# A change to a kernel

A Trainium2 kernel in Tile. Each change is traced through the code before it is run; then its result is given, and at the end why.

## The kernel

This version passes the check below. Parts that the changes do not touch are left out, as marked.

~~~python
import math
from contextlib import ExitStack
import concourse.bass as bass
import concourse.tile as tile
from concourse import mybir
from concourse.masks import make_identity
from concourse._compat import with_exitstack
F32 = mybir.dt.float32
BF16 = mybir.dt.bfloat16
I32 = mybir.dt.int32
AF = mybir.ActivationFunctionType
ALU = mybir.AluOpType
P = 128
EPS = 1e-5
NEG = -(2.0**53)
ALPHA = 0.2
@with_exitstack
def general_path(
    ctx: ExitStack,
    tc: tile.TileContext,
    x: bass.AP,
    adj: bass.AP,
# ... lines 23 to 37 left out
):
    nc = tc.nc
    B, N, D = x.shape
    DFF = W1.shape[1]
    H, HD = 8, D // 8
    SLOT = 64
    NT = N // P
    NPAIR = H // 2
    DC = D // P
    FC = DFF // P
    QW = 512
    NQH = N // QW
    TPH = QW // P
    SCALE = 1.0 / math.sqrt(HD)
    const = ctx.enter_context(tc.tile_pool(name="const", bufs=1))
    xp = ctx.enter_context(tc.tile_pool(name="xp", bufs=2))
    adjp = ctx.enter_context(tc.tile_pool(name="adjp", bufs=2))
    mqp = ctx.enter_context(tc.tile_pool(name="mqp", bufs=NT + 2))
    mkp = ctx.enter_context(tc.tile_pool(name="mkp", bufs=NT))
    bigp = ctx.enter_context(tc.tile_pool(name="bigp", bufs=3))
    midp = ctx.enter_context(tc.tile_pool(name="midp", bufs=5))
    rowp = ctx.enter_context(tc.tile_pool(name="rowp", bufs=5))
    tmpp = ctx.enter_context(tc.tile_pool(name="tmpp", bufs=2))
    smallp = ctx.enter_context(tc.tile_pool(name="smallp", bufs=3))
    psc = ctx.enter_context(tc.tile_pool(name="psc", bufs=3, space=bass.MemoryType.PSUM))
    psm = ctx.enter_context(tc.tile_pool(name="psm", bufs=2, space=bass.MemoryType.PSUM))
    def sc_tile(name):
        return psc.tile([P, 2, QW], F32, tag="sc", name=name)
    def ps_tile(shape, name, dtype=F32):
        return psm.tile(shape, dtype, tag="ps", name=name)
    def load_x():
        xt = xp.tile([P, NT, D], F32, tag="x", name=f"x_{b}")
        nc.sync.dma_start(xt, x[bass.ds(bi, 1)].rearrange("o (t p) d -> p (o t) d", p=P))
        return xt
    def load_mask(t):
        a = adjp.tile([P, N], I32, tag="adj", name=f"adj_{b}_{t}")
        nc.sync.dma_start(a, adj[bass.ds(bi, 1), t * P : (t + 1) * P, :].rearrange("o p k -> p (o k)"))
        m = mqp.tile([P, N], BF16, tag="mq", name=f"mq_{b}_{t}")
        nc.vector.tensor_scalar(m, a, 0.0, NEG, op0=ALU.is_le, op1=ALU.mult)
        return m
    ident = const.tile([P, P], F32, name="ident")
    make_identity(nc, ident)
    identb = const.tile([P, P], BF16, name="identb")
    nc.vector.tensor_copy(identb, ident)
    mhalf = const.tile([P, NT], F32, name="mhalf")
    nc.gpsimd.memset(mhalf, -0.5)
    def broadcast_row(src, name):
        t = const.tile([P, D], F32, name=name)
        nc.scalar.dma_start(t, bass.AP(tensor=src.tensor, offset=src.offset, ap=[[0, P], [1, D]]))
        return t
    def columns(src, n, name):
        t = const.tile([P, n], F32, name=name)
        nc.scalar.dma_start(t, bass.AP(tensor=src.tensor, offset=src.offset, ap=[[1, P], [P, n]]))
        return t
    def weight(src, name):
        k, n = src.shape
        t = const.tile([P, k // P, n], F32, name=name)
        nc.scalar.dma_start(t, src.rearrange("(c p) n -> p c n", p=P))
        return t
# ... lines 97 to 110 left out
    def norm_stats(src, nt, name):
        st = smallp.tile([P, nt, nc.vector.BN_STATS_DIM], F32, tag="st", name=f"st_{name}")
        mv = smallp.tile([P, nt, nc.vector.BN_AGGR_DIM], F32, tag="mv", name=f"mv_{name}")
        for t in range(nt):
            nc.vector.bn_stats(st[:, t, :], src[:, t, :])
            nc.vector.bn_aggr(mv[:, t, :], st[:, t, :])
        ve = smallp.tile([P, nt], F32, tag="ve", name=f"ve_{name}")
        nc.vector.tensor_scalar_add(ve, mv[:, :, 1], EPS)
        rs = smallp.tile([P, nt], F32, tag="rs", name=f"rs_{name}")
        nc.gpsimd.tensor_tensor(rs, ve, mhalf[:, :nt], op=ALU.pow)
        return mv, rs
    def normalize(dst, src, mv, rs, t):
        nc.vector.tensor_scalar(
            dst, src, mv[:, t, 0:1], rs[:, t : t + 1], op0=ALU.subtract, op1=ALU.mult
        )
    b = 0
    with tc.For_i(0, B, 1) as bi:
        xt = load_x()
        mq = [load_mask(t) for t in range(NT)]
        mv, rs = norm_stats(xt, NT, f"a{b}")
        h = midp.tile([P, NT, D], F32, tag="mid", name=f"h_{b}")
# ... lines 132 to 134 left out
        va = bigp.tile([P, NT, H, SLOT], F32, tag="big", name=f"va_{b}")
        nc.gpsimd.memset(va[:, :, :, HD:], 0.0)
        nc.gpsimd.memset(va[:, :, :, HD : HD + 1], 1.0)
        mv, rs = norm_stats(h, NT, f"b{b}")
        kT = bigp.tile([P, NPAIR, N], F32, tag="big", name=f"kT_{b}")
        for t in range(NT):
            nrm = tmpp.tile([P, D], F32, tag="w1", bufs=4, name=f"nrm_{b}_{t}")
# ... lines 142 to 154 left out
        qT = bigp.tile([P, NPAIR, N], F32, tag="big", name=f"qT_{b}")
        for t in range(NT):
            mx = smallp.tile([P, H], F32, tag="mx", name=f"mx_{b}_{t}")
# ... lines 158 to 181 left out
            bad = smallp.tile([P, H], F32, tag="bad", name=f"bad_{b}_{t}")
            nc.vector.tensor_scalar(bad, mx, 1.0e23, 0.0, op0=ALU.mult, op1=ALU.mult)
            qa = tmpp.tile([P, H, SLOT], F32, tag="w2", name=f"qa_{b}_{t}")
# ... lines 185 to 191 left out
            nc.scalar.copy(qT[:, :, t * P : (t + 1) * P], pt)
        mk = []
        for kt in range(NT):
            pt = ps_tile([P, NT, P], f"ptm_{b}_{kt}", BF16)
            for t in range(NT):
                nc.tensor.transpose(pt[:, t, :], mq[t][:, kt * P : (kt + 1) * P], identb)
            m = mkp.tile([P, N], BF16, tag="mk", name=f"mk_{b}_{kt}")
            nc.scalar.copy(m, pt.rearrange("p t q -> p (t q)"))
            mk.append(m)
        def scores(pr, qh, kt):
            sc = sc_tile(f"s2_{b}_{pr}_{qh}_{kt}")
            qs = slice(qh * QW, (qh + 1) * QW)
            for j in range(2):
                nc.tensor.matmul(sc[:, j, :], identb, mk[kt][:, qs], start=True, stop=False)
            for j in range(2):
                r = j * SLOT
                nc.tensor.matmul(
                    sc[:, j, :],
                    kT[r : r + HD + 1, pr, kt * P : (kt + 1) * P],
                    qT[r : r + HD + 1, pr, qs],
                    start=False,
                    stop=True,
                )
            e = rowp.tile([P, 2, QW], F32, tag="row", name=f"e_{b}_{pr}_{qh}_{kt}")
            nc.scalar.activation(e, sc, AF.Exp, scale=SCALE)
            return e
        o_ps = {}
        def weigh(pr, qh, kt, e):
            if kt == 0:
                o_ps[pr, qh] = ps_tile([P, QW], f"o_{b}_{pr}_{qh}")
            o = o_ps[pr, qh]
            for j in range(2):
                nc.tensor.matmul(
                    o[j * SLOT : (j + 1) * SLOT, :],
                    va[:, kt, 2 * pr + j, :],
                    e[:, j, :],
                    start=(kt == 0),
                    stop=(kt == NT - 1),
                )
            if kt < NT - 1:
                return
            os = tmpp.tile([P, QW], F32, tag="w2", name=f"os_{b}_{pr}_{qh}")
            nc.vector.tensor_copy(os, o)
            pt = ps_tile([P, TPH, 2, SLOT], f"pto_{b}_{pr}_{qh}")
            for t in range(TPH):
                nc.tensor.transpose(
                    pt[:, t].rearrange("p j s -> p (j s)"), os[:, t * P : (t + 1) * P], ident
                )
            rl = smallp.tile([P, TPH, 2], F32, tag="rl", name=f"rl_{b}_{pr}_{qh}")
            nc.vector.reciprocal(rl, pt[:, :, :, HD])
            ot = tmpp.tile([P, TPH, 2, HD], F32, tag="w1", bufs=4, name=f"ot_{b}_{pr}_{qh}")
            nc.vector.tensor_mul(
                ot, pt[:, :, :, :HD], rl.unsqueeze(3).to_broadcast([P, TPH, 2, HD])
            )
            hs = h[:, qh * TPH : (qh + 1) * TPH, pr * 2 * HD : (pr + 1) * 2 * HD]
            nc.gpsimd.tensor_add(hs, hs, ot.rearrange("p t j d -> p t (j d)"))
        units = [(pr, qh, kt) for pr in range(NPAIR) for qh in range(NQH) for kt in range(NT)]
        before = None
        for u in units:
            e = scores(*u)
            if before is not None:
                weigh(*before)
            before = (*u, e)
        weigh(*before)
        mv, rs = norm_stats(h, NT, f"c{b}")
        for qh in range(NQH):
            y = rowp.tile([P, TPH, D], F32, tag="row", name=f"y_{b}_{qh}")
            yT = midp.tile([P, DC, QW], F32, tag="mid", name=f"yT_{b}_{qh}")
            for t in range(TPH):
                normalize(y[:, t, :], h[:, qh * TPH + t, :], mv, rs, qh * TPH + t)
            for dc in range(DC):
                pt = ps_tile([P, TPH, P], f"pty_{b}_{qh}_{dc}")
                for t in range(TPH):
                    nc.tensor.transpose(pt[:, t, :], y[:, t, dc * P : (dc + 1) * P], ident)
                nc.vector.tensor_scalar(
# ... lines 267 to 270 left out
                    op0=ALU.mult,
                    op1=ALU.add,
                )
            for t in range(qh * TPH, (qh + 1) * TPH):
                nc.gpsimd.tensor_add(h[:, t, :], h[:, t, :], b2r)
                nc.gpsimd.tensor_add(xt[:, t, :], xt[:, t, :], h[:, t, :])
            hid = bigp.tile([P, FC, QW], F32, tag="big", name=f"hid_{b}_{qh}")
            for f0 in range(0, FC, 2):
# ... lines 279 to 291 left out
            for t in range(TPH):
                po = ps_tile([P, D], f"po_{b}_{qh}_{t}")
                for f in range(FC):
                    nc.tensor.matmul(
# ... lines 296 to 300 left out
                    )
                xs = xt[:, qh * TPH + t, :]
                nc.vector.tensor_add(xs, po, xs)
        mv, rs = norm_stats(xt, NT, f"d{b}")
        fT = midp.tile([P, DC, N], F32, tag="mid", name=f"fT_{b}")
        for qh in range(NQH):
            ft = rowp.tile([P, TPH, D], F32, tag="row", name=f"ft_{b}_{qh}")
            for t in range(TPH):
                normalize(ft[:, t, :], xt[:, qh * TPH + t, :], mv, rs, qh * TPH + t)
            for dc in range(DC):
                pt = ps_tile([P, TPH, P], f"ptf_{b}_{qh}_{dc}")
                for t in range(TPH):
                    nc.tensor.transpose(pt[:, t, :], ft[:, t, dc * P : (dc + 1) * P], ident)
                nc.scalar.activation(
                    fT[:, dc, qh * QW : (qh + 1) * QW], pt.rearrange("p t q -> p (t q)"), AF.Relu
                )
        hT = midp.tile([P, DC, N], F32, tag="mid", name=f"hT_{b}")
        tT = midp.tile([P, DC, N], F32, tag="mid", name=f"tT_{b}")
        def project(dst, wt, src, name, bias=None):
            for oc in range(DC):
                pp = sc_tile(f"{name}_{b}_{oc}")
                for dc in range(DC):
                    for qh in range(NQH):
                        nc.tensor.matmul(
                            pp[:, qh, :],
# ... lines 326 to 330 left out
                pf = pp.rearrange("p c q -> p (c q)")
                if bias is None:
                    nc.scalar.copy(dst[:, oc, :], pf)
                else:
                    nc.vector.tensor_scalar_add(dst[:, oc, :], pf, bias[:, oc : oc + 1])
        project(hT, wl, fT, "phT")
        project(tT, wa, hT, "ptT", a1c)
        pay = ps_tile([P, NT], f"pay_{b}")
        for t in range(NT):
            for dc in range(DC):
# ... lines 341 to 347 left out
        ay = smallp.tile([P, NT], F32, tag="ay", name=f"ay_{b}")
        nc.vector.tensor_copy(ay, pay)
        gw = midp.tile([P, NT, D], F32, tag="mid", name=f"gw_{b}")
        for t0 in range(0, NT, 2):
            pg = ps_tile([P, 2, D], f"pg_{b}_{t0}")
            for t in range(t0, t0 + 2):
                for dc in range(DC):
                    nc.tensor.matmul(
                        pg[:, t - t0, :],
                        fT[:, dc, t * P : (t + 1) * P],
                        wo2[:, dc, :],
                        start=(dc == 0),
                        stop=(dc == DC - 1),
                    )
            nc.vector.tensor_copy(gw[:, t0 : t0 + 2, :], pg)
        def logits(t):
            lp = sc_tile(f"lg_{b}_{t}")
            for dc in range(DC):
                for c in range(NQH):
                    nc.tensor.matmul(
                        lp[:, c, :],
                        tT[:, dc, t * P : (t + 1) * P],
                        hT[:, dc, c * QW : (c + 1) * QW],
                        start=(dc == 0),
                        stop=(dc == DC - 1),
                    )
            e = rowp.tile([P, N], F32, tag="row", name=f"e1_{b}_{t}")
            nc.scalar.activation(
                e, lp.rearrange("p c k -> p (c k)"), AF.Identity, bias=ay[:, t : t + 1]
            )
            m1 = smallp.tile([P, 3], F32, tag="m1", name=f"m1_{b}_{t}")
            nc.vector.tensor_tensor_reduce(
                e, e, mq[t], 1.0, -3.0e38, op0=ALU.add, op1=ALU.max, accum_out=m1[:, 0:1]
            )
            nc.vector.scalar_tensor_tensor(e, e, ALPHA, e, op0=ALU.mult, op1=ALU.max)
            nc.vector.scalar_tensor_tensor(
                m1[:, 1:2], m1[:, 0:1], ALPHA, m1[:, 0:1], op0=ALU.mult, op1=ALU.max
            )
            nc.vector.tensor_scalar_mul(m1[:, 2:3], m1[:, 1:2], -1.0)
            l1 = smallp.tile([P, 2], F32, tag="l1", name=f"l1_{b}_{t}")
            nc.scalar.activation(e, e, AF.Exp, bias=m1[:, 2:3], accum_out=l1[:, 0:1])
            nc.vector.reciprocal(l1[:, 1:2], l1[:, 0:1])
            return e, l1
        def attend(t, e, l1):
            pt = sc_tile(f"ptp_{b}_{t}").rearrange("p c (k q) -> p (c k) q", q=P)
            for kt in range(NT):
                nc.tensor.transpose(pt[:, kt, :], e[:, kt * P : (kt + 1) * P], ident)
            pT = rowp.tile([P, NT, P], F32, tag="row", name=f"pT_{b}_{t}")
            nc.scalar.copy(pT[:, : NT // 2], pt[:, : NT // 2])
            nc.vector.tensor_copy(pT[:, NT // 2 :], pt[:, NT // 2 :])
            pf = ps_tile([P, D], f"pf_{b}_{t}")
            for dc in range(DC):
                nc.tensor.matmul(
                    pf,
                    fT[:, dc, t * P : (t + 1) * P],
                    wo1[:, dc, :],
                    start=(dc == 0),
                    stop=(dc == DC - 1),
                )
            z = tmpp.tile([P, D], F32, tag="w1", bufs=4, name=f"z_{b}_{t}")
            nc.scalar.copy(z, pf)
            pa = ps_tile([P, D], f"pa_{b}_{t}")
            for kt in range(NT):
                nc.tensor.matmul(
                    pa, pT[:, kt, :], gw[:, kt, :], start=(kt == 0), stop=(kt == NT - 1)
                )
            nc.vector.scalar_tensor_tensor(z, pa, l1[:, 1:2], z, op0=ALU.mult, op1=ALU.add)
            en = tmpp.tile([P, D], F32, tag="w1", bufs=4, name=f"en_{b}_{t}")
            nc.vector.tensor_scalar_min(en, z, 0.0)
            nc.scalar.activation(en, en, AF.Exp)
            nc.vector.tensor_scalar_add(en, en, -1.0)
            nc.vector.scalar_tensor_tensor(z, z, 0.0, en, op0=ALU.max, op1=ALU.add)
            nc.gpsimd.tensor_add(z, z, xt[:, t, :])
            nc.sync.dma_start(out[bass.ds(bi, 1), t * P : (t + 1) * P, :].rearrange("o p d -> p (o d)"), z)
        before = None
        for t in range(NT):
            e, l1 = logits(t)
            if before is not None:
                attend(*before)
            before = (t, e, l1)
        attend(*before)
@with_exitstack
def fast_path(
    ctx: ExitStack,
    tc: tile.TileContext,
    x: bass.AP,
    adj: bass.AP,
    gamma1: bass.AP,
    beta1: bass.AP,
# ... lines 437 to 449 left out
):
    nc = tc.nc
    B, N, D = x.shape
    DFF = W1.shape[1]
    H, HD = 8, D // 8
    GH = 4
    NG = H // GH
    NT = N // P
    DC = D // P
    FC = DFF // P
    QW = 512
    NQH = N // QW
    TPH = QW // P
    CW = 256
    NCH = N // CW
    TPC = CW // P
    SCALE = 1.0 / math.sqrt(HD)
    pool = lambda name, bufs, **kw: ctx.enter_context(tc.tile_pool(name=name, bufs=bufs, **kw))
    const = pool("const", 1)
    xap = pool("xap", 2)
    xbp = pool("xbp", NT + 2)
    adjp = pool("adjp", 2)
    mqp = pool("mqp", 2 * NT)
    mkp = pool("mkp", 2 * NT)
    hp = pool("hp", 2)
    vp = pool("vp", 1)
    midp = pool("midp", 3)
    ep = pool("ep", 4)
    lp1 = pool("lp1", 2)
    tmpp = pool("tmpp", 2)
    smallp = pool("smallp", 3)
    psc = pool("psc", 2, space=bass.MemoryType.PSUM)
    pso = pool("pso", 1, space=bass.MemoryType.PSUM)
    psm = pool("psm", 2, space=bass.MemoryType.PSUM)
    def ps_tile(shape, name, dtype=F32):
        return psm.tile(shape, dtype, tag="ps", name=name)
    def load_mask(b, t):
        m = mqp.tile([P, N], BF16, tag="mq", name=f"mq_{b}_{t}")
        for c in range(0, N, QW):
            a = adjp.tile([P, QW], I32, tag="adj", name=f"adj_{b}_{t}_{c}")
            nc.sync.dma_start(a, adj[b, t * P : (t + 1) * P, c : c + QW])
            nc.vector.tensor_scalar(m[:, c : c + QW], a, 0.0, NEG, op0=ALU.is_le, op1=ALU.mult)
        return m
    masks = {}
    def load_masks(b):
        masks[b] = []
        for t in range(NT):
            masks[b].append(load_mask(b, t))
            yield 0.0
    ident = const.tile([P, P], F32, name="ident")
    make_identity(nc, ident)
    identb = const.tile([P, P], BF16, name="identb")
    nc.vector.tensor_copy(identb, ident)
    ones = const.tile([P, HD], F32, name="ones")
    nc.gpsimd.memset(ones, 1.0)
    mhalf = const.tile([P, NT], F32, name="mhalf")
    nc.gpsimd.memset(mhalf, -0.5)
    def broadcast_row(src, name):
        t = const.tile([P, D], F32, name=name)
        nc.scalar.dma_start(t, bass.AP(tensor=src.tensor, offset=src.offset, ap=[[0, P], [1, D]]))
        return t
    def columns(src, n, name):
        t = const.tile([P, n], F32, name=name)
        nc.scalar.dma_start(t, bass.AP(tensor=src.tensor, offset=src.offset, ap=[[1, P], [P, n]]))
        return t
    def weight(src, name, pad=0):
        k, n = src.shape
        t = const.tile([P, k // P, n + pad], F32, name=name)
        nc.scalar.dma_start(t[:, :, :n], src.rearrange("(c p) n -> p c n", p=P))
        return t
# ... lines 520 to 531 left out
    wm = const.tile([P, DC, D], F32, name="wm")
    w_a1 = const.tile([P, DC], F32, name="w_a1")
    def staged(src, name):
        t = ep.tile([P, DC, D], F32, tag="e", name=name)
        nc.scalar.dma_start(t, src.rearrange("(c p) n -> p c n", p=P))
        return t
    def transposed(src, name):
        dst = ep.tile([P, DC, D], F32, tag="e", name=name)
        for oc in range(DC):
            pt = ps_tile([P, DC, P], f"p_{name}_{oc}")
            for ic in range(DC):
                nc.tensor.transpose(pt[:, ic, :], src[:, ic, oc * P : (oc + 1) * P], ident)
            nc.vector.tensor_copy(dst[:, oc, :], pt.rearrange("p c q -> p (c q)"))
        return dst
    def product(dst, lhs, rhs, n, name):
        for oc in range(DC):
            pp = ps_tile([P, n], f"p_{name}_{oc}")
            for kc in range(DC):
                nc.tensor.matmul(
                    pp,
                    lhs[:, kc, oc * P : (oc + 1) * P],
                    rhs[:, kc, :n],
                    start=(kc == 0),
                    stop=(kc == DC - 1),
                )
            nc.vector.tensor_copy(dst[:, oc, :], pp)
    wT = transposed(staged(W, "wl"), "wT")
    waT = transposed(staged(a_12, "wa"), "waT")
    wb = ep.tile([P, DC, D], F32, tag="e", name="wb")
    product(wb, waT, wT, D, "wb")
    product(wm, wT, wb, D, "wm")
    product(w_a1.unsqueeze(2), wT, a1c.unsqueeze(2), 1, "w_a1")
    product(wo2[:, :, D : D + 1], wT, a2c.unsqueeze(2), 1, "w_a2")
    nc.gpsimd.memset(wo2[:, :, D + 1 : D + 2], 0.0)
    def norm_stats(srcs, name):
        nt = len(srcs)
        st = smallp.tile([P, nt, nc.vector.BN_STATS_DIM], F32, tag="st", name=f"st_{name}")
        mv = smallp.tile([P, nt, nc.vector.BN_AGGR_DIM], F32, tag="mv", name=f"mv_{name}")
        for t in range(nt):
            nc.vector.bn_stats(st[:, t, :], srcs[t])
            nc.vector.bn_aggr(mv[:, t, :], st[:, t, :])
        ve = smallp.tile([P, nt], F32, tag="ve", name=f"ve_{name}")
        nc.vector.tensor_scalar_add(ve, mv[:, :, 1], EPS)
        rs = smallp.tile([P, nt], F32, tag="rs", name=f"rs_{name}")
        nc.gpsimd.tensor_tensor(rs, ve, mhalf[:, :nt], op=ALU.pow)
        return mv, rs
    def normalize(dst, src, mv, rs, t):
        nc.vector.tensor_scalar(
            dst, src, mv[:, t, 0:1], rs[:, t : t + 1], op0=ALU.subtract, op1=ALU.mult
        )
    hs = {}
    def prologue(b, st):
        h = hs[b] = hp.tile([P, NT, D], F32, tag="h", name=f"h_{b}")
        for t0 in range(0, NT, TPC):
            ts = range(t0, t0 + TPC)
            xa = xap.tile([P, TPC, D], F32, tag="xa", name=f"xa_{b}_{t0}")
            nc.sync.dma_start(
                xa, x[b, t0 * P : (t0 + TPC) * P, :].rearrange("(t p) d -> p t d", p=P)
            )
            mv, rs = norm_stats([xa[:, i, :] for i in range(TPC)], f"a{b}_{t0}")
            for i, t in enumerate(ts):
                normalize(h[:, t, :], xa[:, i, :], mv, rs, i)
                nc.scalar.activation(h[:, t, :], h[:, t, :], AF.Relu)
            yield 0.0
        va = st["va"] = vp.tile([P, NT, D], F32, tag="va", name=f"va_{b}")
        kT = st["kT"] = vp.tile([P, NG, N], F32, tag="kT", name=f"kT_{b}")
        for t0 in range(0, NT, TPC):
            mv, rs = norm_stats([h[:, t0 + i, :] for i in range(TPC)], f"b{b}_{t0}")
            for i in range(TPC):
                t = t0 + i
                nrm = tmpp.tile([P, D], F32, tag="w1", bufs=4, name=f"nrm_{b}_{t}")
                normalize(nrm, h[:, t, :], mv, rs, i)
                nc.gpsimd.tensor_mul(nrm, nrm, g1)
                nc.gpsimd.tensor_add(va[:, t, :], nrm, be1)
                pt = ps_tile([P, NG, P], f"ptk_{b}_{t}")
                for g in range(NG):
                    nc.tensor.transpose(pt[:, g, :], va[:, t, g * P : (g + 1) * P], ident)
                nc.scalar.copy(kT[:, :, t * P : (t + 1) * P], pt)
            yield 0.5
        yield from turn_masks(b, 0, st)
    def turn_masks(b, qh, st):
        for k0 in range(0, NT, 2):
            pt = ps_tile([P, 2, QW], f"ptm_{b}_{qh}_{k0}", BF16)
            for i in range(2):
                for t in range(TPH):
                    nc.tensor.transpose(
                        pt[:, i, t * P : (t + 1) * P],
                        masks[b][qh * TPH + t][:, (k0 + i) * P : (k0 + i + 1) * P],
                        identb,
                    )
            m = mkp.tile([P, 2, QW], BF16, tag="mk", bufs=NT, name=f"mk_{b}_{qh}_{k0}")
            nc.scalar.copy(m, pt)
            for i in range(2):
                st[qh, k0 + i] = m[:, i, :]
            yield 0.5
    def attention(b, st):
        va, kT, h = st["va"], st["kT"], hs[b]
        def scores(qh, g, kt):
            qs = slice(qh * QW, (qh + 1) * QW)
            sc = [
                psc.tile([P, 2, QW], F32, tag="sc", name=f"s_{b}_{g}_{qh}_{kt}_{i}")
                for i in range(2)
            ]
            for j in range(GH):
                r = slice(j * HD, (j + 1) * HD)
                nc.tensor.matmul(
                    sc[j // 2][:, j % 2, :],
                    kT[r, g, kt * P : (kt + 1) * P],
                    kT[r, g, qs],
                    start=True,
                    stop=True,
                )
            mb = st[qh, kt].unsqueeze(1).to_broadcast([P, 2, QW])
            es = []
            for i in range(2):
                e = ep.tile([P, 2, QW], F32, tag="e", name=f"e_{b}_{g}_{qh}_{kt}_{i}")
                nc.vector.tensor_tensor(e, sc[i], mb, op=ALU.add)
                nc.scalar.activation(e, e, AF.Exp, scale=SCALE)
                es.append(e)
            return es
        acc = {}
        def weigh(qh, g, kt, es):
            if kt == 0:
                acc[g, qh] = [
                    pso.tile([P, QW], F32, tag=n, name=f"{n}_{b}_{g}_{qh}") for n in ("o", "den")
                ]
            o, den = acc[g, qh]
            for dst, lhs in (
                (o, [va[:, kt, (g * GH + j) * HD : (g * GH + j + 1) * HD] for j in range(GH)]),
                (den, [ones] * GH),
            ):
                for j in range(GH):
                    nc.tensor.matmul(
                        dst[j * HD : (j + 1) * HD, :],
                        lhs[j],
                        es[j // 2][:, j % 2, :],
                        start=(kt == 0),
                        stop=(kt == NT - 1),
                    )
            if kt < NT - 1:
                return
            pts = []
            for src, n in ((den, "ds"), (o, "os")):
                c = tmpp.tile([P, QW], F32, tag="w2", bufs=3, name=f"{n}_{b}_{g}_{qh}")
                (nc.vector.tensor_copy if n == "os" else nc.scalar.copy)(c, src)
                pt = ps_tile([P, TPH, P], f"pt{n}_{b}_{g}_{qh}")
                for t in range(TPH):
                    nc.tensor.transpose(pt[:, t, :], c[:, t * P : (t + 1) * P], ident)
                pts.append(pt.rearrange("p t (j d) -> p t j d", d=HD))
            rl = smallp.tile([P, TPH, GH], F32, tag="rl", name=f"rl_{b}_{g}_{qh}")
            nc.vector.reciprocal(rl, pts[0][:, :, :, 0])
            ot = tmpp.tile([P, TPH, GH, HD], F32, tag="w2", bufs=3, name=f"ot_{b}_{g}_{qh}")
            nc.vector.tensor_mul(ot, pts[1], rl.unsqueeze(3).to_broadcast([P, TPH, GH, HD]))
            ho = h[:, qh * TPH : (qh + 1) * TPH, g * P : (g + 1) * P]
            nc.gpsimd.tensor_add(ho, ho, ot.rearrange("p t j d -> p t (j d)"))
        units = [(qh, g, kt) for qh in range(NQH) for g in range(NG) for kt in range(NT)]
        later = turn_masks(b, 1, st)
        before = None
        for i, u in enumerate(units):
            es = scores(*u)
            if before is not None:
                weigh(*before)
            before = (*u, es)
            if i % 2 == 1 and i >= 5:
                next(later, None)
            yield 3.0
        weigh(*before)
        yield 3.0
    def rest(b):
        h, mq = hs.pop(b), masks.pop(b)
        xt = []
        for t in range(NT):
            xt.append(xbp.tile([P, D], F32, tag="xb", name=f"xb_{b}_{t}"))
            nc.sync.dma_start(xt[t], x[b, t * P : (t + 1) * P, :])
        mv, rs = norm_stats([h[:, t, :] for t in range(NT)], f"c{b}")
        yield 1.0
        def expand(c):
            ts = range(c * TPC, (c + 1) * TPC)
            y = tmpp.tile([P, TPC, D], F32, tag="y", name=f"y_{b}_{c}")
            yT = tmpp.tile([P, DC, CW], F32, tag="yT", name=f"yT_{b}_{c}")
            for i, t in enumerate(ts):
                normalize(y[:, i, :], h[:, t, :], mv, rs, t)
                nc.gpsimd.tensor_add(h[:, t, :], h[:, t, :], b2r)
                nc.gpsimd.tensor_add(xt[t], xt[t], h[:, t, :])
            pt = ps_tile([P, DC, CW], f"pty_{b}_{c}")
            for dc in range(DC):
                for i in range(TPC):
                    nc.tensor.transpose(
                        pt[:, dc, i * P : (i + 1) * P], y[:, i, dc * P : (dc + 1) * P], ident
                    )
            for dc in range(DC):
                nc.vector.tensor_scalar(
                    yT[:, dc, :],
                    pt[:, dc, :],
                    g2[:, dc : dc + 1],
                    be2[:, dc : dc + 1],
                    op0=ALU.mult,
                    op1=ALU.add,
                )
            yield 0.5
            hid = midp.tile([P, FC, CW], F32, tag="mid", name=f"hid_{b}_{c}")
            for f0 in range(0, FC, 2):
                ph = ps_tile([P, 2, CW], f"ph_{b}_{c}_{f0}")
                for i in range(2):
                    for dc in range(DC):
                        nc.tensor.matmul(
                            ph[:, i, :],
                            w1[:, dc, (f0 + i) * P : (f0 + i + 1) * P],
                            yT[:, dc, :],
                            start=(dc == 0),
                            stop=(dc == DC - 1),
                        )
                nc.vector.tensor_tensor(
                    hid[:, f0 : f0 + 2, :],
                    ph,
                    b1c[:, f0 : f0 + 2].unsqueeze(2).to_broadcast([P, 2, CW]),
                    op=ALU.add,
                )
                yield 1.7
            nc.scalar.activation(hid, hid, AF.Gelu)
            return hid
        def contract(c, hid):
            for i in range(TPC):
                t = c * TPC + i
                po = ps_tile([P, D], f"po_{b}_{t}")
                for f in range(FC):
                    nc.tensor.matmul(
                        po,
                        hid[:, f, i * P : (i + 1) * P],
                        w2[:, f, :],
                        start=(f == 0),
                        stop=(f == FC - 1),
                    )
                    if f == FC // 2 - 1:
                        yield 1.7
                nc.vector.tensor_add(xt[t], po, xt[t])
                yield 1.7
        before = None
        for c in range(NCH):
            hid = yield from expand(c)
            if before is not None:
                yield from contract(*before)
            before = (c, hid)
        yield from contract(*before)
        mv, rs = norm_stats(xt, f"d{b}")
        fT = midp.tile([P, DC, N], F32, tag="mid", name=f"fT_{b}")
        for c in range(NCH):
            ft = tmpp.tile([P, TPC, D], F32, tag="y", name=f"ft_{b}_{c}")
            pt = ps_tile([P, DC, CW], f"ptf_{b}_{c}")
            for i in range(TPC):
                t = c * TPC + i
                normalize(ft[:, i, :], xt[t], mv, rs, t)
                for dc in range(DC):
                    nc.tensor.transpose(
                        pt[:, dc, i * P : (i + 1) * P], ft[:, i, dc * P : (dc + 1) * P], ident
                    )
            nc.scalar.activation(fT[:, :, c * CW : (c + 1) * CW], pt, AF.Relu)
            yield 0.5
        tT = midp.tile([P, DC, N], F32, tag="mid", name=f"tT_{b}")
        for qh in range(NQH):
            for oc in range(DC):
                pp = ps_tile([P, QW], f"ptT_{b}_{oc}_{qh}")
                for dc in range(DC):
                    nc.tensor.matmul(
# ... lines 796 to 806 left out
                )
                yield 1.7
        gw = midp.tile([P, NT, D + 2], F32, tag="gw", bufs=1, name=f"gw_{b}")
        for t in range(NT):
            pg = ps_tile([P, D + 2], f"pg_{b}_{t}")
            for dc in range(DC):
                nc.tensor.matmul(
                    pg,
                    fT[:, dc, t * P : (t + 1) * P],
                    wo2[:, dc, :],
                    start=(dc == 0),
                    stop=(dc == DC - 1),
                )
            nc.scalar.copy(gw[:, t, :], pg)
            yield 0.9
        def logits(t):
            e = lp1.tile([P, N], F32, tag="e1", name=f"e1_{b}_{t}")
            for c in range(NQH):
                lg = ps_tile([P, QW], f"lg_{b}_{t}_{c}")
                for dc in range(DC):
                    nc.tensor.matmul(
                        lg,
                        tT[:, dc, t * P : (t + 1) * P],
                        fT[:, dc, c * QW : (c + 1) * QW],
                        start=(dc == 0),
                        stop=(dc == DC - 1),
                    )
                nc.scalar.activation(
                    e[:, c * QW : (c + 1) * QW], lg, AF.Identity, bias=gw[:, t, D : D + 1]
                )
                yield 1.7
            m1 = smallp.tile([P, 3], F32, tag="m1", name=f"m1_{b}_{t}")
            nc.vector.tensor_tensor_reduce(
                e, e, mq[t], 1.0, -3.0e38, op0=ALU.add, op1=ALU.max, accum_out=m1[:, 0:1]
            )
            nc.vector.scalar_tensor_tensor(e, e, ALPHA, e, op0=ALU.mult, op1=ALU.max)
            nc.vector.scalar_tensor_tensor(
                m1[:, 1:2], m1[:, 0:1], ALPHA, m1[:, 0:1], op0=ALU.mult, op1=ALU.max
            )
            nc.vector.tensor_scalar_mul(m1[:, 2:3], m1[:, 1:2], -1.0)
            l1 = smallp.tile([P, 2], F32, tag="l1", name=f"l1_{b}_{t}")
            nc.scalar.activation(e, e, AF.Exp, bias=m1[:, 2:3], accum_out=l1[:, 0:1])
            nc.vector.reciprocal(l1[:, 1:2], l1[:, 0:1])
            return e, l1
        def attend(t, e, l1):
            z = tmpp.tile([P, D], F32, tag="w1", bufs=4, name=f"z_{b}_{t}")
            pf = ps_tile([P, D], f"pf_{b}_{t}")
            for dc in range(DC):
                nc.tensor.matmul(
                    pf,
                    fT[:, dc, t * P : (t + 1) * P],
                    wo1[:, dc, :],
                    start=(dc == 0),
                    stop=(dc == DC - 1),
                )
            nc.scalar.copy(z, pf)
            pTs = []
            for k0 in range(0, NT, TPH):
                pt = ps_tile([P, TPH, P], f"ptp_{b}_{t}_{k0}")
                for i in range(TPH):
                    nc.tensor.transpose(pt[:, i, :], e[:, (k0 + i) * P : (k0 + i + 1) * P], ident)
                pT = lp1.tile([P, TPH, P], F32, tag="pT", bufs=3, name=f"pT_{b}_{t}_{k0}")
                nc.scalar.copy(pT, pt)
                pTs.append(pT)
            yield 1.7
            pa = ps_tile([P, D], f"pa_{b}_{t}")
            for kt in range(NT):
                nc.tensor.matmul(
                    pa,
                    pTs[kt // TPH][:, kt % TPH, :],
                    gw[:, kt, :D],
                    start=(kt == 0),
                    stop=(kt == NT - 1),
                )
                if kt == TPH - 1:
                    yield 1.7
            nc.vector.scalar_tensor_tensor(z, pa, l1[:, 1:2], z, op0=ALU.mult, op1=ALU.add)
            en = tmpp.tile([P, D], F32, tag="w1", bufs=4, name=f"en_{b}_{t}")
            nc.vector.tensor_scalar_min(en, z, 0.0)
            nc.scalar.activation(en, en, AF.Exp)
            nc.vector.tensor_scalar_add(en, en, -1.0)
            nc.vector.scalar_tensor_tensor(z, z, 0.0, en, op0=ALU.max, op1=ALU.add)
            nc.gpsimd.tensor_add(z, z, xt[t])
            nc.sync.dma_start(out[b, t * P : (t + 1) * P, :], z)
            yield 1.7
        before = None
        for t in range(NT):
            e, l1 = yield from logits(t)
            if before is not None:
                yield from attend(*before)
            before = (t, e, l1)
        yield from attend(*before)
    PROLOGUE, LAG = 0.1, 0.06
    A_US, B_US = 33 * 3.0, 148.0
    def stream_a():
        for b in range(B):
            st = {}
            for i, _ in enumerate(prologue(b, st)):
                yield b + PROLOGUE * i / 12
            loads = load_masks(b + 1) if b + 1 < B else iter(())
            done = 0.0
            for n, us in enumerate(attention(b, st)):
                done += us
                if n % 4 == 3:
                    next(loads, None)
                yield b + PROLOGUE + (1 - PROLOGUE) * done / A_US
            for _ in loads:
                pass
    def stream_b():
        for b in range(B):
            done = 0.0
            yield b + 1 + LAG
            for us in rest(b):
                done += us
                yield b + 1 + LAG + done / B_US
    for _ in load_masks(0):
        pass
    streams = [stream_a(), stream_b()]
    places = [next(s, None) for s in streams]
    while any(p is not None for p in places):
        i = min((p, i) for i, p in enumerate(places) if p is not None)[1]
        places[i] = next(streams[i], None)
BOUND = 72.0
def kernel_body(tc, x, adj, gamma1, beta1, *rest):
    nc = tc.nc
    D = x.shape[2]
    with tc.tile_pool(name="bound", bufs=1) as pool:
        r = pool.tile([1, 2, D], F32, name="bound_rows")
        for i, src in enumerate((gamma1, beta1)):
            nc.sync.dma_start(
                r[:, i, :], bass.AP(tensor=src.tensor, offset=src.offset, ap=[[0, 1], [1, D]])
            )
        m = pool.tile([1, 2], F32, name="bound_max")
        nc.vector.tensor_reduce(
            m, r, axis=mybir.AxisListType.X, op=ALU.max, apply_absolute_value=True
        )
        s = pool.tile([1, 1], F32, name="bound_sum")
        nc.vector.tensor_scalar_mul(s, m[:, 1:2], math.sqrt(32.0))
        nc.vector.scalar_tensor_tensor(s, m[:, 0:1], 16.0, s, op0=ALU.mult, op1=ALU.add)
        flag = pool.tile([1, 1], I32, name="bounded")
        nc.vector.tensor_scalar(
            flag, s, math.sqrt(BOUND * math.sqrt(32.0)), None, op0=ALU.is_le
        )
        bounded = nc.values_load(flag[0:1, 0:1], min_val=0, max_val=1)
    with tc.If(bounded > 0) as cond:
        fast_path(tc, x, adj, gamma1, beta1, *rest)
    with cond.Else():
        general_path(tc, x, adj, gamma1, beta1, *rest)
_INS = [
    "x", "adj", "L0_gnn_gamma1", "L0_gnn_beta1", "L0_gnn_gamma2", "L0_gnn_beta2",
    "L0_gnn_W1", "L0_gnn_b1", "L0_gnn_W2", "L0_gnn_b2",
    "L1_gnn_W", "L1_gnn_a_1", "L1_gnn_a_2", "L1_gnn_a_12", "L1_gnn_W_1", "L1_gnn_W_2",
]
def kernel(**inputs):
    import numpy as _np
    import concourse.bacc as _bacc
    import concourse.tile as _tile
    from concourse import mybir as _mybir
    from concourse.bass_utils import run_bass_kernel_spmd as _run
    nc = _bacc.Bacc("TRN2", target_bir_lowering=False, num_devices=1)
    arrays, args = {}, []
    for name in _INS:
        a = _np.ascontiguousarray(inputs[name])
        arrays[f"in_{name}_dram"] = a
        args.append(nc.dram_tensor(f"in_{name}_dram", a.shape, _mybir.dt.from_np(a.dtype), kind="ExternalInput").ap())
    shape = inputs["x"].shape
    args.append(nc.dram_tensor("out_0_dram", shape, _mybir.dt.float32, kind="ExternalOutput").ap())
# ... lines 974 to 978 left out
~~~

## The check

Each version is built for the chip and then run in the instruction-level simulator with its race detector on. The run must end, and the outputs must be finite and agree with the reference within bounds. A version can fail by a data race, a semaphore race, a deadlock, NaN or inf, wrong values, a read of memory that it has not written, or a refusal by the build. The simulator fills memory that was never written with NaN and refuses most reads of bytes that still belong to an earlier tile. Tile gives a tile its slot at its first write; tiles of one tag take their slots in the order in which the code first writes them, while other ready work may be reordered; a deadlock over slots is found when the kernel is built. The race detector takes semaphore waits and drains, with what follows from them, as order. Queue order serves between TensorE's matmuls and transposes, except in the row-tile case below; on another engine it does not order a compute instruction's write after an earlier compute instruction's read, whatever the distance. It also counts as data races, when nothing orders them, two engines on one PSUM bank and 32-partition quadrant, reads included; two matmuls from different row tiles of one tiling mode into one bank and quadrant; and two Pool instructions in which different Q7 cores both read or both write the same 16 partitions, the cores being counted from each operand's start partition. A wait on an engine's compute instruction covers its earlier compute instructions. Most reads of SBUF or PSUM bytes last written under another tensor's name are refused, padding included.

## Change 1, to the kernel above

~~~diff
--- before.py
+++ after.py
@@ -469,10 +469,10 @@
     xap = pool("xap", 2)
     xbp = pool("xbp", NT + 2)
     adjp = pool("adjp", 2)
-    mqp = pool("mqp", 2 * NT)
-    mkp = pool("mkp", 2 * NT)
+    mqp = pool("mqp", 2)
+    mkp = pool("mkp", 2)
     hp = pool("hp", 2)
-    vp = pool("vp", 1)
+    vp = pool("vp", 2)
     midp = pool("midp", 3)
     ep = pool("ep", 4)
     lp1 = pool("lp1", 2)
@@ -483,19 +483,13 @@
     psm = pool("psm", 2, space=bass.MemoryType.PSUM)
     def ps_tile(shape, name, dtype=F32):
         return psm.tile(shape, dtype, tag="ps", name=name)
-    def load_mask(b, t):
-        m = mqp.tile([P, N], BF16, tag="mq", name=f"mq_{b}_{t}")
+    def load_mask(b, t, tag, bufs):
+        m = mqp.tile([P, N], BF16, tag=tag, bufs=bufs, name=f"{tag}_{b}_{t}")
         for c in range(0, N, QW):
-            a = adjp.tile([P, QW], I32, tag="adj", name=f"adj_{b}_{t}_{c}")
+            a = adjp.tile([P, QW], I32, tag="adj", name=f"adj_{tag}_{b}_{t}_{c}")
             nc.sync.dma_start(a, adj[b, t * P : (t + 1) * P, c : c + QW])
             nc.vector.tensor_scalar(m[:, c : c + QW], a, 0.0, NEG, op0=ALU.is_le, op1=ALU.mult)
         return m
-    masks = {}
-    def load_masks(b):
-        masks[b] = []
-        for t in range(NT):
-            masks[b].append(load_mask(b, t))
-            yield 0.0
     ident = const.tile([P, P], F32, name="ident")
     make_identity(nc, ident)
     identb = const.tile([P, P], BF16, name="identb")
@@ -583,16 +577,16 @@
     def prologue(b, st):
         h = hs[b] = hp.tile([P, NT, D], F32, tag="h", name=f"h_{b}")
         for t0 in range(0, NT, TPC):
-            ts = range(t0, t0 + TPC)
             xa = xap.tile([P, TPC, D], F32, tag="xa", name=f"xa_{b}_{t0}")
             nc.sync.dma_start(
                 xa, x[b, t0 * P : (t0 + TPC) * P, :].rearrange("(t p) d -> p t d", p=P)
             )
             mv, rs = norm_stats([xa[:, i, :] for i in range(TPC)], f"a{b}_{t0}")
-            for i, t in enumerate(ts):
+            for i in range(TPC):
+                t = t0 + i
                 normalize(h[:, t, :], xa[:, i, :], mv, rs, i)
                 nc.scalar.activation(h[:, t, :], h[:, t, :], AF.Relu)
-            yield 0.0
+            yield
         va = st["va"] = vp.tile([P, NT, D], F32, tag="va", name=f"va_{b}")
         kT = st["kT"] = vp.tile([P, NG, N], F32, tag="kT", name=f"kT_{b}")
         for t0 in range(0, NT, TPC):
@@ -603,27 +597,26 @@
                 normalize(nrm, h[:, t, :], mv, rs, i)
                 nc.gpsimd.tensor_mul(nrm, nrm, g1)
                 nc.gpsimd.tensor_add(va[:, t, :], nrm, be1)
+            yield
+            for i in range(TPC):
+                t = t0 + i
                 pt = ps_tile([P, NG, P], f"ptk_{b}_{t}")
                 for g in range(NG):
                     nc.tensor.transpose(pt[:, g, :], va[:, t, g * P : (g + 1) * P], ident)
                 nc.scalar.copy(kT[:, :, t * P : (t + 1) * P], pt)
-            yield 0.5
-        yield from turn_masks(b, 0, st)
+            yield
     def turn_masks(b, qh, st):
-        for k0 in range(0, NT, 2):
-            pt = ps_tile([P, 2, QW], f"ptm_{b}_{qh}_{k0}", BF16)
-            for i in range(2):
-                for t in range(TPH):
-                    nc.tensor.transpose(
-                        pt[:, i, t * P : (t + 1) * P],
-                        masks[b][qh * TPH + t][:, (k0 + i) * P : (k0 + i + 1) * P],
-                        identb,
-                    )
-            m = mkp.tile([P, 2, QW], BF16, tag="mk", bufs=NT, name=f"mk_{b}_{qh}_{k0}")
-            nc.scalar.copy(m, pt)
-            for i in range(2):
-                st[qh, k0 + i] = m[:, i, :]
-            yield 0.5
+        m = st[qh] = mkp.tile([P, NT, QW], BF16, tag="mk", name=f"mk_{b}_{qh}")
+        ahead = load_mask(b, qh * TPH, "mqa", 2)
+        for t in range(TPH):
+            mq, ahead = ahead, None
+            if t + 1 < TPH:
+                ahead = load_mask(b, qh * TPH + t + 1, "mqa", 2)
+            yield
+            pt = ps_tile([P, NT, P], f"ptm_{b}_{qh}_{t}", BF16)
+            for kt in range(NT):
+                nc.tensor.transpose(pt[:, kt, :], mq[:, kt * P : (kt + 1) * P], identb)
+            nc.scalar.copy(m[:, :, t * P : (t + 1) * P], pt)
     def attention(b, st):
         va, kT, h = st["va"], st["kT"], hs[b]
         def scores(qh, g, kt):
@@ -641,7 +634,7 @@
                     start=True,
                     stop=True,
                 )
-            mb = st[qh, kt].unsqueeze(1).to_broadcast([P, 2, QW])
+            mb = st[qh][:, kt, :].unsqueeze(1).to_broadcast([P, 2, QW])
             es = []
             for i in range(2):
                 e = ep.tile([P, 2, QW], F32, tag="e", name=f"e_{b}_{g}_{qh}_{kt}_{i}")
@@ -685,32 +678,27 @@
             ho = h[:, qh * TPH : (qh + 1) * TPH, g * P : (g + 1) * P]
             nc.gpsimd.tensor_add(ho, ho, ot.rearrange("p t j d -> p t (j d)"))
         units = [(qh, g, kt) for qh in range(NQH) for g in range(NG) for kt in range(NT)]
-        later = turn_masks(b, 1, st)
         before = None
-        for i, u in enumerate(units):
+        for u in units:
             es = scores(*u)
             if before is not None:
                 weigh(*before)
             before = (*u, es)
-            if i % 2 == 1 and i >= 5:
-                next(later, None)
-            yield 3.0
+            yield
         weigh(*before)
-        yield 3.0
     def rest(b):
-        h, mq = hs.pop(b), masks.pop(b)
+        h = hs.pop(b)
         xt = []
         for t in range(NT):
             xt.append(xbp.tile([P, D], F32, tag="xb", name=f"xb_{b}_{t}"))
             nc.sync.dma_start(xt[t], x[b, t * P : (t + 1) * P, :])
-        mv, rs = norm_stats([h[:, t, :] for t in range(NT)], f"c{b}")
-        yield 1.0
         def expand(c):
             ts = range(c * TPC, (c + 1) * TPC)
+            mv, rs = norm_stats([h[:, t, :] for t in ts], f"c{b}_{c}")
             y = tmpp.tile([P, TPC, D], F32, tag="y", name=f"y_{b}_{c}")
             yT = tmpp.tile([P, DC, CW], F32, tag="yT", name=f"yT_{b}_{c}")
             for i, t in enumerate(ts):
-                normalize(y[:, i, :], h[:, t, :], mv, rs, t)
+                normalize(y[:, i, :], h[:, t, :], mv, rs, i)
                 nc.gpsimd.tensor_add(h[:, t, :], h[:, t, :], b2r)
                 nc.gpsimd.tensor_add(xt[t], xt[t], h[:, t, :])
             pt = ps_tile([P, DC, CW], f"pty_{b}_{c}")
@@ -773,14 +761,14 @@
                 yield from contract(*before)
             before = (c, hid)
         yield from contract(*before)
-        mv, rs = norm_stats(xt, f"d{b}")
         fT = midp.tile([P, DC, N], F32, tag="mid", name=f"fT_{b}")
         for c in range(NCH):
+            mv, rs = norm_stats(xt[c * TPC : (c + 1) * TPC], f"d{b}_{c}")
             ft = tmpp.tile([P, TPC, D], F32, tag="y", name=f"ft_{b}_{c}")
             pt = ps_tile([P, DC, CW], f"ptf_{b}_{c}")
             for i in range(TPC):
                 t = c * TPC + i
-                normalize(ft[:, i, :], xt[t], mv, rs, t)
+                normalize(ft[:, i, :], xt[t], mv, rs, i)
                 for dc in range(DC):
                     nc.tensor.transpose(
                         pt[:, dc, i * P : (i + 1) * P], ft[:, i, dc * P : (dc + 1) * P], ident
@@ -819,7 +807,7 @@
                 )
             nc.scalar.copy(gw[:, t, :], pg)
             yield 0.9
-        def logits(t):
+        def logits(t, mq):
             e = lp1.tile([P, N], F32, tag="e1", name=f"e1_{b}_{t}")
             for c in range(NQH):
                 lg = ps_tile([P, QW], f"lg_{b}_{t}_{c}")
@@ -837,7 +825,7 @@
                 yield 1.7
             m1 = smallp.tile([P, 3], F32, tag="m1", name=f"m1_{b}_{t}")
             nc.vector.tensor_tensor_reduce(
-                e, e, mq[t], 1.0, -3.0e38, op0=ALU.add, op1=ALU.max, accum_out=m1[:, 0:1]
+                e, e, mq, 1.0, -3.0e38, op0=ALU.add, op1=ALU.max, accum_out=m1[:, 0:1]
             )
             nc.vector.scalar_tensor_tensor(e, e, ALPHA, e, op0=ALU.mult, op1=ALU.max)
             nc.vector.scalar_tensor_tensor(
@@ -890,28 +878,25 @@
             nc.sync.dma_start(out[b, t * P : (t + 1) * P, :], z)
             yield 1.7
         before = None
+        mq = load_mask(b, 0, "mqb", 3)
         for t in range(NT):
-            e, l1 = yield from logits(t)
+            ahead = load_mask(b, t + 1, "mqb", 3) if t + 1 < NT else None
+            e, l1 = yield from logits(t, mq)
+            mq = ahead
             if before is not None:
                 yield from attend(*before)
             before = (t, e, l1)
         yield from attend(*before)
-    PROLOGUE, LAG = 0.1, 0.06
-    A_US, B_US = 33 * 3.0, 148.0
+    LAG = -0.1
+    B_US = 141.0
+    def spread(pieces, n, start, end):
+        yield start
+        for i, _ in enumerate(pieces):
+            yield start + (end - start) * (i + 1) / n
+    states = [{} for _ in range(B + 1)]
     def stream_a():
         for b in range(B):
-            st = {}
-            for i, _ in enumerate(prologue(b, st)):
-                yield b + PROLOGUE * i / 12
-            loads = load_masks(b + 1) if b + 1 < B else iter(())
-            done = 0.0
-            for n, us in enumerate(attention(b, st)):
-                done += us
-                if n % 4 == 3:
-                    next(loads, None)
-                yield b + PROLOGUE + (1 - PROLOGUE) * done / A_US
-            for _ in loads:
-                pass
+            yield from spread(attention(b, states[b]), 32, b, b + 1)
     def stream_b():
         for b in range(B):
             done = 0.0
@@ -919,9 +904,14 @@
             for us in rest(b):
                 done += us
                 yield b + 1 + LAG + done / B_US
-    for _ in load_masks(0):
-        pass
-    streams = [stream_a(), stream_b()]
+    def stream_c():
+        for b in range(B):
+            yield from spread(prologue(b, states[b]), 12, b - 0.6, b - 0.05)
+    def stream_m():
+        for b in range(B):
+            for qh in range(NQH):
+                yield from spread(turn_masks(b, qh, states[b]), 4, b + 0.5 * qh - 0.4, b + 0.5 * qh - 0.03)
+    streams = [stream_a(), stream_b(), stream_c(), stream_m()]
     places = [next(s, None) for s in streams]
     while any(p is not None for p in places):
         i = min((p, i) for i, p in enumerate(places) if p is not None)[1]
~~~

### Trace

1. Hunks in order.
- Pools: `mqp` 2·NT→2, `mkp` 2·NT→2, `vp` 1→2 (tags va, kT).
- `load_mask` takes tag and bufs; `masks` and `load_masks` removed.
- `prologue`: index rewrite, new yields, transposes of `va` moved after a yield, `turn_masks` call removed.
- `turn_masks`: one `mk` tile [P, NT, QW] per (b, qh), loads tag "mqa" (2 slots), PSUM `pt` [P, NT, P] bf16.
- `scores`: mask read becomes `st[qh][:, kt, :]`.
- `attention`: `later` removed, last yield removed.
- `rest`: `norm_stats` "c" moved into `expand` per chunk, "d" per chunk; `logits` takes `mq`, tag "mqb" (3 slots).
- Scheduling: `LAG = -0.1`, `B_US = 141`, four streams a, b, c, m.

2. Shapes. `spread(attention, 32, ...)` and the passing `A_US = 33 * 3.0` give NQH·NG·NT = 32. With NG = 2, NQH = N/512 and NT = N/128, N = 1024. So NT = 8, NQH = 2, TPH = 4, TPC = 2, NCH = 4; `g * P` over NG = 2 gives D = 256, DC = 2. The B_US sum in the old code: 1.0 + expand 4·(0.5 + 1.7·FC/2) + contract 4·6.8 + 2 + 6.8 + 7.2 + logits 27.2 + attend 40.8 = 114.2 + 3.4·FC. FC = 8 gives 141.4; the constant 148 is a pacing figure and does not fix FC. DFF is not printed; FC = 8 is used below for places only.

3. How places work. A stream yields place p and its next piece is traced when p is the smallest. `spread` yields `start`, and piece i (from 0) is traced at start + (end−start)·i/n. After the n-th yield, the generator's tail is traced at `end`. Tile draws dependencies from the order of tracing.

4. Prologue. 4 + 8 = 12 yields; pieces at b−0.6+0.0458·i, last piece at b−0.096. `st["va"]`, `st["kT"]`, `hs[b]` are set before `attention(b)` starts at b, so the lookups succeed. `h` has 2 slots: h_{b+1} is first written at b+0.4; h_{b−1} is last read in `expand(3)` of rest(b−1), whose place is b−0.1+(7.3+14.1+14.1)/141 ≈ b+0.15. The slot is free by then. va and kT of b+1 are written from b+0.58, and those of b−1 end at b; two slots suffice.

5. `turn_masks`. Piece 0 loads masks t=0,1; piece 1 transposes t=0, copies, and loads t=2 into the slot of t=0, whose readers are already traced. Piece 2 handles t=1 and loads t=3, piece 3 handles t=2, and the tail at `end` handles t=3. At most two mqa tiles are live. For qh=0 the tail is at b−0.03, before unit 0 at b. For qh=1 the tail is at b+0.47, before unit 16 at b+0.5. `pt` is 8·128·2 = 2048 bytes, one bank. `m[p, kt, t*P+q]` holds mask[query t·128+q, key kt·128+p], matching the key-on-partition scores. The operand `m[:, kt, :]` is bf16 in SBUF beside one PSUM input, which is legal.

6. `mk` slots. mk(b,0) is first written at b−0.31 and last read by unit 15 at b+0.469. mk(b,1) is first written at b+0.19 and last read by unit 31 at b+0.969. mk(b+1,0) is first written at b+0.69, after mk(b,0) ends. mk(b+1,1) at b+1.19 follows the end of mk(b,1). Two slots hold.

7. SBUF change per partition, in KiB: mq 16·2 = 32 becomes mqa 4 + mqb 6 = 10; mk 8·2 = 16 becomes 2·8 = 16; va and kT grow from 16 to 32. The net is −6, so space closes.

8. Question: does rest(b) read `h` before attention(b) has finished writing it? Writers: `nc.gpsimd.tensor_add(ho, ho, ...)` at kt = 7 of each (qh, g). `weigh` of unit u is traced in piece u+1.
- (0,0), u=7: b+0.25. (0,1), u=15: b+0.5. Tiles 0–3 are complete.
- (1,0), u=23: b+0.75, tiles 4–7, columns 0–127.
- (1,1), u=31: the tail, at b+1.0, tiles 4–7, columns 128–255.

Readers: rest(b) starts at b+0.9. `expand(0)` reads tiles 0,1 at 0.9. Its yields total 0.5+4·1.7 = 7.3, and after the last one the Gelu is traced, `before` is None, and `expand(1)` starts at 0.9+7.3/141 = 0.952, reading tiles 2,3. After expand(1) (14.6) and contract(0) (4·1.7 = 6.8), `expand(2)` starts at done = 21.4, place 0.9+0.152 = 1.052, above 1.0. So the tail `weigh(*before)` is traced first. For FC = 4: 3.9+3.9+6.8 = 14.6, place 1.0035, still above 1.0. For FC = 2 the count differs, but the B_US sum (113.2+3.4·FC after removing `yield 1.0`, 140.4 at FC = 8) agrees with 141 and settles FC = 8. Tiles 4–7 are read after their last write.

9. Per-chunk stats. `mv, rs` of `expand` are local and indexed by i in 0..1, with `mhalf[:, :2]`. Chunk "d" reads `xt[2c:2c+2]` after the final `contract`. Each st/mv/ve/rs tile is allocated and consumed inside one piece in every stream, so 3 slots cannot be held across a yield.

10. Question: can `ps` (2 slots) be overcommitted with four streams? `po` and `pa` in rest are held across one yield, one at a time within a batch; rest(b) ends before stream b begins rest(b+1), as they are one generator. The remaining slot serves others. Prologue `ptk` and mask `pt` are each read by the copy right after them. In `weigh` the tail holds two `ps` tiles: `pts[0]` (den) is first read by `nc.vector.reciprocal(rl, pts[0]...)`, which is written after the transposes into `pts[1]`. If `po` or `pa` is held at that point, pts[0] takes the second slot, and pts[1] needs a slot freed either by pts[0]'s reciprocal or by `po`. The reciprocal depends only on pts[0], not on pts[1], and ready work may be reordered, so it runs and frees that slot. `tensor_mul` on VectorE then follows. No cycle forms.

11. Other tags across streams. w1 (4 slots): `z` is held across yields, `en` and `nrm` are short, so at most three are live. adj tiles are consumed at once. mqb: mq(t) and ahead(t+1) live, 3 slots. xb (10 slots): 8 loads at b+1.9 while rest(b) has finished tracing, so the slots free in order. `hid` tags in mid are unchanged in order. `e` in ep: two es of `before` plus two new, 4 slots. The prologue of batch 0 is traced after the setup tiles of tag e are consumed.

12. Removed waits. All semaphores come from Tile; the new PSUM `pt` is written by TensorE and read only by ScalarE. No new kind of Pool instruction is added; Pool adds on `h` start at partition 0 for all operands.

13. Weighing. No certain fault was found. The riskiest new access is `norm_stats([h[:, t, :] for t in ts])` in `expand(2)`, closed by its place 1.052 falling after the tail `weigh(*before)` at 1.0. The residual risk is a slot deadlock on `ps` or xb under the denser interleave. The version is expected to pass.

Verdict before the run: it passes the check (chance of passing: 77 in 100).

### Result

The version passed the check. It also gave the right result on a Trainium2 chip.

## Why change 1 passed

A near version read memory that it had not written, or went out of bounds:

~~~text
RuntimeError: Attempt to read data for sbuf tensor mk_0_0_310 (id: 62) accessed memory that's partially uninitialized
~~~

From that version to this one:

~~~diff
--- before.py
+++ after.py
@@ -888,6 +888,6 @@
             before = (t, e, l1)
         yield from attend(*before)
-    LAG = -0.2
-    B_US = 148.0
+    LAG = -0.1
+    B_US = 141.0
     def spread(pieces, n, start, end):
         yield start
@@ -911,5 +911,5 @@
         for b in range(B):
             for qh in range(NQH):
-                yield from spread(turn_masks(b, qh, states[b]), 4, b + 0.5 * qh - 0.4, b + 0.5 * qh)
+                yield from spread(turn_masks(b, qh, states[b]), 4, b + 0.5 * qh - 0.4, b + 0.5 * qh - 0.03)
     streams = [stream_a(), stream_b(), stream_c(), stream_m()]
     places = [next(s, None) for s in streams]
~~~

Tile draws dependencies from the order in which the code is traced, so a read traced before its writer does not wait for that writer. The tightest place is the last quarter of each `mk` tile. `turn_masks` yields before each transpose, so the copy for t = 3, `nc.scalar.copy(m[:, :, t * P : (t + 1) * P], pt)`, is traced in the generator's tail, at the `end` given to `spread`.

In the near version `end` is `b + 0.5 * qh`. For b = 0, qh = 0 that is 0, the same place as the first unit of `attention`. The line `min((p, i) for ...)` breaks the tie by stream index, and `stream_a` (index 0) comes before `stream_m` (index 3). So `scores(0, 0, 0)` reads `st[qh][:, kt, :]` over 512 columns while columns 384 to 511 have no writer yet. The message names `mk_0_0` as partially uninitialized; it does not name the reader, which is likely this `tensor_tensor`.

The passing line ends at `b + 0.5 * qh - 0.03`: −0.03 before unit 0 at 0, and 0.47 before unit 16 at 0.5. The rule comes from the code's scheduling loop. The simulator run and the chip run both gave right results with that margin.

The trace in hindsight. The forecast was right. Step 5 decided it as far as the reported fault goes: it placed the tail of `turn_masks` at b−0.03 and b+0.47, ahead of units 0 and 16. The sum in step 2 is right: the terms without FC add to 1 + 2 + 27.2 + 2 + 6.8 + 7.2 + 27.2 + 40.8 = 114.2, and `expand` adds 4·1.7·FC/2 = 3.4·FC, so FC = 8 gives 141.4. FC = 8 in steps 2, 4 and 8 was inferred, since DFF is not printed, and step 10 rested on Tile reordering the reciprocal. The pass settles the slot doubts on `ps` and `xb` for this build.

To carry over. Where generators are interleaved by a place number, work out the place of the code after each generator's last `yield`, and check that every write whose data a read needs is traced before that read, with ties resolved as the selection line resolves them.
